# A change to a kernel

A Trainium2 kernel in raw Bass. Each change is traced through the code before it is run; then its result is given, and at the end why.

## The kernel

This version passes the check below. Parts that the changes do not touch are left out, as marked.

~~~python
from contextlib import ExitStack
import concourse.bass as bass
from concourse import mybir
ALU = mybir.AluOpType
ACT = mybir.ActivationFunctionType
F32 = mybir.dt.float32
F32R = mybir.dt.float32r
I8 = mybir.dt.int8
I32 = mybir.dt.int32
AX = mybir.AxisListType
P = 128
SEQ = 256
D = 128
HEADS, DH = 16, 64
PAIRS = HEADS // 2
CH = HEADS * DH
E, DFF = 8, 512
FB = DFF // P
EPS = 1e-5
GT = 512
LOGIT_MIN = -3.5
LEVELS = [16, 8, 4, 2, 1]
MID, S32, S64, S128 = 0, SEQ, SEQ + SEQ // 2, 2 * SEQ
VER = 5 * SEQ // 2
NEG = -3.0e38
def build(nc, x, w_in, w_out, b_in, b_v, cols, alpha, alpha_row, w1, w2, w_router, out):
    T = x.shape[0]
    NT = T // P
    G = T // GT
    TG = GT // P
    NB = GT // SEQ
    outer = ExitStack()
    with outer:
        def sb(name, shape, dt=F32, ctx=outer):
            return ctx.enter_context(nc.sbuf_tensor(name, shape, dt))
        def sem(name, ctx=outer):
            return ctx.enter_context(nc.semaphore(name))
# ... lines 38 to 52 left out
def attention(nc, sb_, sem_, x, w_in, w_out, b_in, b_v, cols, alpha, alpha_row, w1, w2, w_router,
# ... lines 54 to 56 left out
    with ctx:
        def sb(name, shape, dt=F32):
            return sb_(name, shape, dt, ctx)
        def sem(name):
            return sem_(name, ctx)
# ... lines 62 to 65 left out
        STG, CHUNK = 2, 512
# ... lines 67 to 106 left out
        ring = ctx.enter_context(nc.psum_tensor("ring", [P, 2, 512], F32))
        sc = ctx.enter_context(nc.psum_tensor("sc", [P, NB, 2, 512], F32))
        ps_o = ctx.enter_context(nc.psum_tensor("ps_o", [P, 512], F32))
        ps_y = ctx.enter_context(nc.psum_tensor("ps_y", [P, 512], F32))
# ... lines 111 to 161 left out
        FIRST = len(chunks)
# ... lines 163 to 183 left out
        LAST_USES = len(body_uses) + 1
# ... lines 185 to 187 left out
        def use_of(kind, own=True):
            if not own:
                return ahead + start_uses.index(kind)
            return LAST_USES - 1 if kind == ("last_y",) else body_uses.index(kind)
        def full_at(i, g):
            return i // 2 + 1 if g is None else len(start_uses) // 2 + g * (len(body_uses) // 2) + i // 2 + 1
        def read_by(kind, g):
            if kind[0] == "turn_z":
                return xn_raw, g + 1
            if kind[0] == "v":
                return v_ready, 2 * TG * g + kind[1] + 1
            if kind[0] == "turn_y":
                return y_read, 1 + g + 1
            _, p, j = kind
            return (raw_ready, 2 * (PAIRS * g + p) + j + 1) if j < 2 else (gate_ready, PAIRS * g + p + 1)
        block = ctx.enter_context(nc.Block())
        @block.sync
        def _(sp):
            xv = x.rearrange("(t p) d -> p t d", p=P)
            def rows_in(g):
                sp.dma_start(x_all[:, g * TG:(g + 1) * TG, :], xv[:, g * TG:(g + 1) * TG, :])\
                  .then_inc(x0_in if g == 0 else x_loaded, 16)
            rows_in(0)
            small = [(col[:], cols), (bi[:], b_in), (bv[:], b_v.to_broadcast([P, CH])), (al_row, alpha_row),
                     (wr_sb[:], w_router)]
            for n, (src, _, _, c) in enumerate(chunks):
                if n == FIRST:
                    for g in range(1, G):
                        rows_in(g)
                if n in staged and staged.index(n) >= STG:
                    sp.wait_ge(lo_done, staged[staged.index(n) - STG] + 1)
                sp.dma_start(landing[n], src[:, c:c + CHUNK]).then_inc(arrival[n][0], 16)
                if n < len(small):
                    sp.dma_start(*small[n]).then_inc(small_in, 16)
        @block.gpsimd
        def _(pool):
            nc.gpsimd.memset(ident[:], 1.0).then_inc(mask_ready, 1)
            nc.gpsimd.memset(causal, 1.0).then_inc(mask_ready, 1)
            pool.wait_ge(mask_ready, 2)
            nc.gpsimd.affine_select(out=ident[:], in_=ident[:], compare_op=ALU.is_equal, fill=0.0, base=0,
                                    pattern=[[1, P]], channel_multiplier=-1).then_inc(ident_ready, 1)
            for t in (0, 2):
                nc.gpsimd.affine_select(out=causal[:, t, :], in_=causal[:, t, :], compare_op=ALU.is_ge, fill=0.0,
                                        base=0, pattern=[[1, P]], channel_multiplier=-1).then_inc(mask_ready, 1)
            nc.gpsimd.iota(it[:, 0, :], pattern=[[1, P]], base=0, channel_multiplier=0).then_inc(iota_ready, 1)
            nc.gpsimd.iota(it[:, 1, :], pattern=[[0, P]], base=0, channel_multiplier=1).then_inc(iota_ready, 1)
            nc.gpsimd.memset(a_sb[:], 0.0).then_inc(zeros_ready, 1)
            for n, (_, hi, lo, c) in enumerate(chunks):
                h, l = hi[:, c:c + CHUNK], lo[:, c:c + CHUNK]
                if n < FIRST:
                    pool.wait_ge(hi_done, n + 1)
                else:
                    pool.wait_ge(*arrival[n])
                    nc.gpsimd.tensor_copy(h, landing[n]).then_inc(ffn_split, 1)
                    pool.wait_ge(ffn_split, n - FIRST + 1)
                nc.gpsimd.tensor_tensor(l, landing[n], h.bitcast(F32), ALU.subtract).then_inc(lo_done, 1)
        @block.scalar
        def _(act):
            act.dma_start(al[:], alpha).then_inc(al_in, 16)
            def high(n):
                _, hi, _, c = chunks[n]
                act.wait_ge(*arrival[n])
                nc.scalar.activation(hi[:, c:c + CHUNK], landing[n], ACT.Copy).then_inc(hi_done, 1)
            def deviations(g, which):
                act.wait_ge(stats_done, 2 * g + which + 1)
                nc.scalar.activation(std[:], mv[:, :, 1], ACT.Sqrt, bias=eps_col[:, 0:1])\
                  .then_inc(std_done, 1)
            def rows_of(buf, g, t):
                return buf[:, bass.ds(g * TG + t, 1), :].rearrange("p a d -> p (a d)")
            def normalised(dst, src, g, rstd_, shift_):
                act.sem_inc(scale_turn, 1)
                for t in range(TG):
                    last = nc.scalar.activation(dst(t), rows_of(src, g, t), ACT.Identity, bias=shift_[:, t:t + 1],
                                                scale=rstd_[:, t:t + 1])
                return last
            def write_u(g):
                act.wait_ge(scale_ready, 2 * g + 1)
                normalised(lambda t: rows_of(u_all, g, t), x_all, g, rstd, shift).then_inc(u_ready, 1)
            def write_z(g):
                act.wait_ge(scale_ready, 2 * g + 2)
                normalised(lambda t: z[:, t, :], u_all, g, rstd, shift).then_inc(z_ready, 1)
            def filled(i, g):
                act.wait_ge(ring_full[i % 2], full_at(i, g))
                return ring[:, i % 2, :]
            def xn_out(g, i, at):
                src = filled(i, at)
                nc.scalar.activation(xn_hi[:], src, ACT.Identity, bias=col[:, 2:3], scale=col[:, 1:2])
                nc.scalar.activation(xn[:], src, ACT.Identity, bias=col[:, 2:3], scale=col[:, 1:2])\
                  .then_inc(xn_raw, 1)
            def evac_qk(p, g, uses, at):
                for j, dst in enumerate((q_raw, k_raw)):
                    src = filled(uses[j], at)
                    act.wait_ge(ver_ready, 2 * (PAIRS * g + p) + j + 1)
                    nc.scalar.activation(dst[:], src, ACT.Identity, bias=bi[:, j, p:p + 1]).then_inc(raw_ready, 1)
            def evac_gate(p, g, uses, at):
                src = filled(uses[2], at)
                act.wait_ge(og_ready, PAIRS * g + p + 1)
                nc.scalar.activation(gate[:, p % 2, :], src, ACT.Silu, bias=bi[:, 2, p:p + 1])\
                  .then_inc(gate_ready, 1)
            def uses_of(p, own=True):
                return [use_of(("proj", p, j), own) for j in range(3)]
# ... lines 289 to 341 left out
        def _(pe):
            def three(dst, w_hi, w_lo, x_hi, x_lo, start=True, stop=True):
                nc.tensor.matmul(dst, w_hi, x_hi, start=start, stop=False)
                nc.tensor.matmul(dst, w_hi, x_lo, start=False, stop=False)
                return nc.tensor.matmul(dst, w_lo, x_hi, start=False, stop=stop)
            def at(i, before=None):
                if before:
                    pe.wait_ge(*before)
                return ring[:, i % 2, :], ring_full[i % 2]
            def turn(dst, full, src):
                for t in range(TG):
                    mm = nc.tensor.transpose(dst[:, t * P:(t + 1) * P], src[:, t * P:(t + 1) * P], ident[:])
                mm.then_inc(full, 1)
            def value(use, bank):
                dst, full = bank
                h, t = divmod(use, TG)
                rows, c = slice(t * P, (t + 1) * P), slice(h * 512, (h + 1) * 512)
                three(dst, xn_hi[:, rows], xn_lo[:, rows], wi_hi[:, 3, c], wi_lo[:, 3, c]).then_inc(full, 1)
            def proj(p, j, bank):
                dst, full = bank
                c = slice(p * P, (p + 1) * P)
                three(dst, wi_hi[:, j, c], wi_lo[:, j, c], xn_hi[:], xn_lo[:]).then_inc(full, 1)
            z_flat = z[:].rearrange("p t d -> p (t d)")
            def body(g, last, levels):
                R = 1 + len(levels)
                def claim(kind, own=True):
                    i = use_of(kind, own)
                    if i == 0:
                        before = gate_ready, PAIRS * g + 1
                    elif i == 1:
                        before = y_read, g + 1
                    else:
                        before = read_by(body_uses[i - 2], g + 1 if i - 2 >= ahead else g)
                    return at(i, before)
                def diagonal(p, b, r, c0):
                    h = slice(r * DH, (r + 1) * DH)
                    for t in range(2):
                        mm = nc.tensor.matmul(sc[:, b, r, 2 * t * P:2 * t * P + P],
                                              kv[h, p % 2, b, c0 + t * P:c0 + (t + 1) * P],
                                              qv[h, p % 2, b, c0 + t * P:c0 + (t + 1) * P],
                                              start=True, stop=True)
                    return mm
# ... lines 384 to 402 left out
                def finer(p):
                    n = PAIRS * g + p
                    for i, L in enumerate(levels):
                        pe.wait_ge(lv_ready, len(levels) * n + i + 1)
                        for b in range(NB):
                            pe.wait_ge(a_ready, 2 * R * n + 2 * (i + 1) + b + 1)
                            for r in range(2):
                                mm = diagonal(p, b, r, S32)
                            mm.then_inc(sc_done, 1)
# ... lines 412 to 431 left out
                def project_out(p):
                    n = PAIRS * g + p
                    pe.wait_ge(og_ready, 2 + n + 1)
                    three(ps_y[:], wo_hi[:, p, :], wo_lo[:, p, :], og_hi[:], og_lo[:], start=(p == 0),
                          stop=(p == PAIRS - 1)).then_inc(wo_done, 1)
# ... lines 437 to 473 left out
            def groups(levels):
                pe.sem_inc(sc_done, 2 * (1 + len(levels)) + 1)
                with pe.Fori(0, G - 1) as g:
                    body(g, False, levels)
                body(G - 1, True, levels)
            def start_claim(i):
                return at(i, read_by(start_uses[i - 2], 0) if i >= 2 else None)
# ... lines 481 to 487 left out
            for j in range(3):
                pe.wait_ge(lo_done, 2 + j)
                proj(0, j, start_claim(1 + TG + j))
            pe.sem_inc(out_done, 2)
            pe.sem_inc(wo_done, 1)
            pe.wait_ge(narrow_ready, 1)
            small_logit = pe.value_load(narrow[0:1, 0:1], min_val=0, max_val=1)
# ... lines 495 to 499 left out
        def _(dve):
            step = [0]
            def chain(ins):
                step[0] += 1
                ins.then_inc(dve_step, 1)
                dve.wait_ge(dve_step, step[0])
            def rows_of(buf, g, t):
                return buf[:, bass.ds(g * TG + t, 1), :].rearrange("p a d -> p (a d)")
            def moments(src, g, mv_, link):
                dve.sem_inc(norm_turn, 1)
                for t in range(TG):
                    last = nc.vector.bn_stats(stats[:, t, :], rows_of(src, g, t))
                link(last)
                dve.sem_inc(norm_turn, 1)
                for t in range(TG):
                    last = nc.vector.bn_aggr(mv_[:, t, :], stats[:, t, :])
                return last
            def scales(mv_, std_, rstd_, shift_, link):
                link(nc.vector.reciprocal(rstd_[:], std_[:]))
                return nc.vector.scalar_tensor_tensor(out=shift_[:], in0=mv_[:, :, 0], scalar=-1.0, in1=rstd_[:],
                                                      op0=ALU.mult, op1=ALU.mult)
            def rows_a(g, link):
                if link is not chain:
                    dve.wait_ge(z_ready, g)
                moments(x_all, g, mv, link).then_inc(stats_done, 1)
            def rows_b(g, link):
                dve.wait_ge(std_done, 2 * g + 1)
                scales(mv, std, rstd, shift, link).then_inc(scale_ready, 1)
            def rows_c(g, link):
                dve.wait_ge(u_ready, g + 1)
                moments(u_all, g, mv, link).then_inc(stats_done, 1)
            def rows_d(g, link):
                r = bass.ds(g * TG, TG)
                link(nc.vector.tensor_tensor(x_all[:, r, :], x_all[:, r, :], u_all[:, r, :], ALU.add))
                dve.wait_ge(std_done, 2 * g + 2)
                scales(mv, std, rstd, shift, link).then_inc(scale_ready, 1)
            def split_xn(g):
                dve.wait_ge(xn_raw, g + 1)
                nc.vector.tensor_tensor(xn_lo[:], xn[:], xn_hi[:].bitcast(F32), ALU.subtract).then_inc(xn_ready, 1)
            def filled(i, g):
                dve.wait_ge(ring_full[i % 2], full_at(i, g))
                return ring[:, i % 2, :]
            def value_out(use, src):
                h, t = divmod(use, TG)
                c = slice(h * 512, (h + 1) * 512)
                nc.vector.tensor_tensor(v_sb[:, t, c], src, bv[:, c], ALU.add).then_inc(v_ready, 1)
            def doubled(ks):
                for k in ks:
                    a_k = pow_up[:, :, k:k + 1].to_broadcast([P, PAIRS, k])
                    nc.vector.tensor_tensor(pow_up[:, :, k + 1:2 * k + 1], pow_up[:, :, 1:k + 1], a_k, ALU.mult)
                    chain(nc.vector.tensor_tensor(pow_dn[:, :, 128 - 2 * k:128 - k], pow_dn[:, :, 128 - k:128],
                                                  a_k, ALU.mult))
            dve.sem_inc(ver_ready, 2)
            dve.sem_inc(a_ready, 2)
            dve.sem_inc(o_read, 1)
            dve.sem_inc(y_read, 1)
            dve.sem_inc(og_ready, 2)
            nc.vector.memset(eps_col[:], EPS).then_inc(eps_ready, 1)
            nc.vector.memset(pow_up[:, :, 0], 1.0)
# ... lines 559 to 582 left out
            def groups(levels):
                R = 1 + len(levels)
                def decayed(dst, raw, p, odd, tab_mid, tab):
                    def spans(L):
                        return raw[:].rearrange("c (b n o l) -> c b n o l", b=NB, o=2, l=L)[:, :, :, odd, :]
# ... lines 588 to 602 left out
                def up(p, L):
                    return pow_up[:, p:p + 1, 0:L]
                def down(p, L):
                    return pow_dn[:, p:p + 1, P - L:P]
                def versions_q(p, g):
                    n = PAIRS * g + p
                    dve.wait_ge(sc_done, 2 * R * n + 1)
                    dve.wait_ge(raw_ready, 2 * n + 1)
                    decayed(qv, q_raw, p, 1, mid_q, up).then_inc(ver_ready, 1)
                def versions_k(p, g):
                    n = PAIRS * g + p
                    dve.wait_ge(raw_ready, 2 * n + 2)
                    decayed(kv, k_raw, p, 0, mid_k, down).then_inc(ver_ready, 1)
                def versions(p, g):
                    versions_q(p, g)
                    versions_k(p, g)
                def keep(b, i):
                    m = mask[:, i, :, :].rearrange("p t q -> p (t q)").unsqueeze(1)
                    dve.sem_inc(keep_turn, 1)
                    nc.vector.copy_predicated(a_sb[:, b, :, :], m.to_broadcast([P, 2, 3 * P]),
                                              sc[:, b, :, 0:3 * P]).then_inc(a_ready, 1)
                def level(dst, p, tab, L):
                    return nc.vector.tensor_tensor(
                        dst[:, p % 2, :, S32:S32 + SEQ].rearrange("c b (n l) -> c b n l", l=L),
                        dst[:, p % 2, :, MID:MID + SEQ].rearrange("c b (n l) -> c b n l", l=L),
                        tab(p, L).unsqueeze(1).to_broadcast([P, NB, SEQ // L, L]), ALU.mult)
                def masked(p, g):
                    n = PAIRS * g + p
                    for b in range(NB):
                        dve.wait_ge(sc_done, 2 * R + 1 + 2 * R * n + b + 1)
                        dve.wait_ge(out_done, 2 * n + b + 1)
                        keep(b, 0)
                    for i, L in enumerate(levels):
                        level(qv, p, up, L)
                        level(kv, p, down, L).then_inc(lv_ready, 1)
                        for b in range(NB):
                            dve.wait_ge(sc_done, 2 * R + 1 + 2 * R * n + 2 * (i + 1) + b + 1)
                            keep(b, 1 + i)
                def gated(p, g):
                    n = PAIRS * g + p
                    dve.wait_ge(out_done, 2 + 2 * n + 2)
                    dve.wait_ge(gate_ready, n + 1)
                    nc.vector.tensor_tensor(og[:], ps_o[:], gate[:, p % 2, :], ALU.mult).then_inc(o_read, 1)
                    dve.wait_ge(o_read, 1 + n + 1)
                    dve.wait_ge(wo_done, n + 1)
                    nc.vector.tensor_copy(og_hi[:], og[:]).then_inc(og_raw, 1)
                    dve.wait_ge(og_raw, n + 1)
                    nc.vector.tensor_tensor(og_lo[:], og[:], og_hi[:].bitcast(F32), ALU.subtract)\
                      .then_inc(og_ready, 1)
                def first_scores(g):
                    versions_k(0, g)
                    dve.wait_ge(lo_done, FIRST)
                    versions(1, g)
                    value_out(TG, filled(use_of(("v", TG)), g))
                    masked(0, g)
                STEPS = 7
                def body(g, last):
                    done = [0]
                    def link(ins):
                        done[0] += 1
                        ins.then_inc(u_step, 1)
                        dve.wait_ge(u_step, STEPS * g + done[0])
                    for p in range(1, PAIRS):
                        if 2 <= p < PAIRS - 1:
                            versions(p + 1, g)
                        if not last and p in (2, 3, 4, 5):
                            if p == 2:
                                dve.wait_ge(x_loaded, 16 * (G - 1))
                            (rows_a, rows_b, rows_c, rows_d)[p - 2](g + 1, link)
                        masked(p, g)
                        if p < TG:
                            value_out(TG + p, filled(use_of(("v", TG + p)), g))
                        if p == PAIRS - 1 and not last:
                            for t in range(TG):
                                value_out(t, filled(use_of(("v", t), False), g))
                        gated(p, g)
                        if p == PAIRS - 2 and not last:
                            split_xn(g + 1)
                    if not last:
                        versions_q(0, g + 1)
                    src = filled(use_of(("last_y",) if last else ("turn_y",)), g)
                    r = bass.ds(g * TG, TG)
                    nc.vector.tensor_tensor(x_all[:, r, :], src.rearrange("p (t d) -> p t d", t=TG),
                                            x_all[:, r, :], ALU.add).then_inc(y_read, 1)
                    dve.wait_ge(y_read, 1 + g + 1)
                    if not last:
                        first_scores(g + 1)
                    moments(x_all, g, mv3, link).then_inc(stats3_done, 1)
                    if not last:
                        gated(0, g + 1)
                        versions(2, g + 1)
                    dve.wait_ge(std3_done, g + 1)
                    scales(mv3, std3, rstd3, shift3, link).then_inc(scale3_ready, 1)
                    assert done[0] == (2 if last else STEPS), done
                versions_q(0, 0)
                first_scores(0)
                gated(0, 0)
                versions(2, 0)
                with dve.Fori(0, G - 1) as g:
                    body(g, False)
                body(G - 1, True)
            def general_masks():
                nc.vector.tensor_copy(mask[:, 0, :, :], causal)
                nc.vector.memset(mask[:, 1:, 1, :], 0)
                dve.wait_ge(iota_ready, 2)
                apart, test = y_sb[:, 2 * P:3 * P], y_sb[:, 3 * P:4 * P]
                xor = og[:, 3 * P:4 * P].bitcast(I32)
                chain(nc.vector.tensor_tensor(xor, it[:, 0, :], it[:, 1, :], ALU.bitwise_xor))
                chain(nc.vector.tensor_copy(apart, xor))
                for i, L in enumerate(LEVELS):
                    chain(nc.vector.tensor_scalar(test, apart, float(L), None, ALU.is_ge))
                    chain(nc.vector.scalar_tensor_tensor(out=test, in0=apart, scalar=float(2 * L), in1=test,
                                                         op0=ALU.is_lt, op1=ALU.mult))
                    for t in (0, 2):
                        last = nc.vector.tensor_tensor(mask[:, 1 + i, t, :], test, causal[:, t, :], ALU.mult)
                    chain(last)
                chain(nc.vector.tensor_scalar(test, apart, 32.0, None, ALU.is_ge))
                chain(nc.vector.scalar_tensor_tensor(out=test, in0=apart, scalar=0.0, in1=test,
                                                     op0=ALU.is_equal, op1=ALU.add))
                for t in (0, 2):
                    last = nc.vector.tensor_tensor(mask[:, 0, t, :], test, causal[:, t, :], ALU.mult)
                chain(last)
            small_logit = dve.value_load(narrow[0:1, 0:1], min_val=0, max_val=1)
            before_masks = step[0]
            with dve.If(small_logit):
                general_masks()
                groups(LEVELS)
            with dve.Else():
                step[0] = before_masks
                chain(nc.vector.tensor_copy(mask[:, 0, :, :], causal))
                groups([])
def experts(nc, sb_, sem_, out, x_all, u_all, ident, ffn_w, wr_sb, NT, G, TG):
    T = NT * P
    HR = 4
    K = E * FB
    ctx = ExitStack()
    with ctx:
        def sb(name, shape, dt=F32):
            return sb_(name, shape, dt, ctx)
        def sem(name):
            return sem_(name, ctx)
        xt = sb("xt", [P, T])
        xt_hi = sb("xt_hi", [P, T], F32R)
        xt_lo = sb("xt_lo", [P, T], F32R)
        lg = sb("lg", [P, NT, E])
        ex = sb("ex", [P, NT, E])
        cand = sb("cand", [P, NT, E])
        first = sb("first", [P, NT, E])
        second = sb("second", [P, NT, E])
        rest = sb("rest", [P, NT, E])
        red = sb("red", [P, NT])
        rank = sb("rank", [P, E])
        gates = sb("gates", [P, NT, 64], F32R)
        gates_t = sb("gates_t", [64, T], F32R)
        pick_f = sb("pick_f", [64, E, P])
        pick = sb("pick", [64, E, P], F32R)
        h = sb("h", [P, 2, GT])
        h_hi = sb("h_hi", [P, HR, GT], F32R)
        h_lo = sb("h_lo", [P, HR, GT], F32R)
        gb = sb("gb", [P, 2, GT])
        part = sb("part", [P, GT])
        acc = sb("acc", [P, GT])
        ps = ctx.enter_context(nc.psum_tensor("ps", [P, 8, 512], F32))
        Y, GB, TR = 4, 6, 7
        dve_step2 = sem("dve_step2")
        turned = sem("turned")
        xt_ready = sem("xt_ready")
        xt_high_ready = sem("xt_high_ready")
        xt_split = sem("xt_split")
        logits_done = sem("logits_done")
        centred = sem("centred")
        exp_done = sem("exp_done")
        rank_ready = sem("rank_ready")
        pick_ready = sem("pick_ready")
        pick_split = sem("pick_split")
        gates_ready = sem("gates_ready")
        gates_turned = sem("gates_turned")
        gates_t_ready = sem("gates_t_ready")
        h_full = sem("h_full")
        h_act = sem("h_act")
        h_split = sem("h_split")
        y_step = sem("y_step")
        gb_full = sem("gb_full")
        gb_turn = sem("gb_turn")
        gb_ready = sem("gb_ready")
        y_used = sem("y_used")
        acc_step = sem("acc_step")
        acc_turned = sem("acc_turned")
        out_ready = sem("out_ready")
        out_sent = sem("out_sent")
        block = ctx.enter_context(nc.Block())
        @block.sync
        def _(sp):
            ov = out.rearrange("(t p) d -> p t d", p=P)
            for g in range(G):
                sp.wait_ge(out_ready, g + 1)
                sp.dma_start(ov[:, g * TG:(g + 1) * TG, :], x_all[:, g * TG:(g + 1) * TG, :]).then_inc(out_sent, 16)
            sp.wait_ge(out_sent, 16 * G)
        @block.gpsimd
        def _(pool):
            for e in range(E):
                last = nc.gpsimd.memset(rank[:, e:e + 1], float(E - e))
            last.then_inc(rank_ready, 1)
            nc.gpsimd.memset(pick_f[:], 1.0).then_inc(pick_ready, 1)
            pool.wait_ge(pick_ready, 1)
            for k in range(2):
                rows = slice(32 * k, 32 * k + 32)
                nc.gpsimd.affine_select(out=pick_f[rows, :, :], in_=pick_f[rows, :, :], compare_op=ALU.is_equal,
                                        fill=0.0, base=0, pattern=[[-1, E], [0, P]],
                                        channel_multiplier=1).then_inc(pick_ready, 1)
        LAG = 2
        AHEAD_PE, AHEAD = 4, 6
        @block.scalar
        def _(act):
            def xt_high(g):
                nc.scalar.activation(xt_hi[:, g * GT:(g + 1) * GT], ps[:, g, :], ACT.Copy).then_inc(xt_high_ready, 1)
            for g in range(G):
                act.wait_ge(turned, g + 1)
                if g == 0:
                    xt_high(g)
                nc.scalar.activation(xt[:, g * GT:(g + 1) * GT], ps[:, g, :], ACT.Copy).then_inc(xt_ready, 1)
            act.wait_ge(centred, 1)
            nc.scalar.activation(ex[:], lg[:], ACT.Exp).then_inc(exp_done, 1)
            def block_out(k, g):
                n = K * g + k
                k = k % K
                act.wait_ge(h_full, n + 1)
                act.wait_ge(h_split, n + 1)
                nc.scalar.activation(h[:, k % 2, :], ps[:, k % HR, :], ACT.Silu).then_inc(h_act, 1)
                act.wait_ge(y_step, n + 1)
                nc.scalar.activation(h_hi[:, k % HR, :], ps[:, k % HR, :], ACT.Silu).then_inc(h_act, 1)
            def gates_out(m):
                act.wait_ge(gb_full, m + 1)
                act.wait_ge(y_used, m + 1)
            def expert_gates(k, g):
                e = k % K // FB
                gates_out(E * g + k // FB)
                nc.scalar.activation(gb[:, e % 2, :], ps[:, GB, :], ACT.Copy).then_inc(gb_ready, 1)
            for k in range(HR):
                block_out(k, 0)
            for g in range(G):
                act.wait_ge(gates_turned, g + 1)
                nc.scalar.activation(gates_t[:, g * GT:(g + 1) * GT], ps[0:64, (GB, TR)[g % 2], :], ACT.Copy)\
                  .then_inc(gates_t_ready, 1)
            act.sem_inc(gb_ready, 1)
            for k in range(HR, AHEAD):
                block_out(k, 0)
            expert_gates(FB - 1, 0)
            def body(g, last):
                for k in range(AHEAD, K if last else K + AHEAD):
                    block_out(k, g)
                    if k % FB == FB - 1:
                        expert_gates(k, g)
            with act.Fori(0, G - 1) as g:
                body(g, False)
            body(G - 1, True)
        @block.tensor
        def _(pe):
            def three(dst, w_hi, w_lo, x_hi, x_lo, start=True, stop=True):
                nc.tensor.matmul(dst, w_hi, x_hi, start=start, stop=False)
                nc.tensor.matmul(dst, w_hi, x_lo, start=False, stop=False)
                return nc.tensor.matmul(dst, w_lo, x_hi, start=False, stop=stop)
            def cols(g):
                return bass.ds(g * GT, GT)
            def hidden(k, g):
                g = g + k // K
                k = k % K
                e, f = divmod(k, FB)
                three(ps[:, k % HR, :], ffn_w[0][:, e, f, :], ffn_w[1][:, e, f, :], xt_hi[:, cols(g)],
                      xt_lo[:, cols(g)]).then_inc(h_full, 1)
            def spread_gates(k, g):
                g = g + k // K
                e = k % K // FB
                pe.wait_ge(gb_ready, E * g + e + 1)
                pe.sem_inc(gb_turn, 1)
                nc.tensor.matmul(ps[:, GB, :], pick[:, e, :], gates_t[:, cols(g)], start=True, stop=True)\
                  .then_inc(gb_full, 1)
            def back(k, g):
                g = g + k // K
                k = k % K
                e, f = divmod(k, FB)
                if f == 0:
                    pe.wait_ge(y_used, E * g + e + 1)
                pe.wait_ge(h_split, 2 + K * g + k + 1)
                three(ps[:, Y + e % 2, :], ffn_w[2][:, e, f, :], ffn_w[3][:, e, f, :], h_hi[:, k % HR, :],
                      h_lo[:, k % HR, :], start=(f == 0), stop=(f == FB - 1)).then_inc(y_step, 1)
            for g in range(G):
                for t in range(TG):
                    mm = nc.tensor.transpose(ps[:, g, t * P:(t + 1) * P], u_all[:, g * TG + t, :], ident[:])
                mm.then_inc(turned, 1)
            for g in range(G):
                pe.wait_ge(xt_ready, g + 1)
                for t in range(g * TG, (g + 1) * TG):
                    mm = nc.tensor.matmul(ps[:, TR, t * E:(t + 1) * E], xt[:, t * P:(t + 1) * P], wr_sb[:],
                                          start=True, stop=True)
            mm.then_inc(logits_done, 1)
            pe.sem_inc(y_step, HR)
            pe.wait_ge(xt_split, 1)
            for k in range(LAG):
                hidden(k, 0)
            for k in range(LAG):
                hidden(k + LAG, 0)
                back(k, 0)
            pe.wait_ge(gates_ready, 1)
            for g in range(G):
                if g >= 2:
                    pe.wait_ge(gates_t_ready, g - 1)
                for t in range(TG):
                    mm = nc.tensor.transpose(ps[0:64, (GB, TR)[g % 2], t * P:(t + 1) * P],
                                             gates[:, g * TG + t, :].bitcast(F32), ident[:])
                mm.then_inc(gates_turned, 1)
            for k in range(LAG, AHEAD_PE):
                hidden(k + LAG, 0)
                back(k, 0)
            pe.wait_ge(gates_t_ready, G)
            pe.wait_ge(pick_split, 1)
            spread_gates(FB - 1, 0)
            pe.wait_ge(xt_split, G)
            def body(g, last):
                for k in range(AHEAD_PE, K if last else K + AHEAD_PE):
                    if k + LAG < K or not last:
                        hidden(k + LAG, g)
                        if (k + LAG) % FB == FB - 1:
                            spread_gates(k + LAG, g)
                    back(k, g)
                pe.wait_ge(acc_step, E * (g + 1))
                for t in range(TG):
                    mm = nc.tensor.transpose(ps[:, TR, t * P:(t + 1) * P], acc[:, t * P:(t + 1) * P], ident[:])
                mm.then_inc(acc_turned, 1)
            with pe.Fori(0, G - 1) as g:
                body(g, False)
            body(G - 1, True)
        @block.vector
        def _(dve):
            step = [0]
            def chain(ins):
                step[0] += 1
                ins.then_inc(dve_step2, 1)
                dve.wait_ge(dve_step2, step[0])
            dve.wait_ge(rank_ready, 1)
            nc.vector.memset(gates[:].bitcast(F32), 0.0)
            dve.wait_ge(pick_ready, 3)
            nc.vector.tensor_copy(pick[:], pick_f[:]).then_inc(pick_split, 1)
            def split_xt(g):
                cols = slice(g * GT, (g + 1) * GT)
                dve.wait_ge(xt_ready, g + 1)
                if g == 0:
                    dve.wait_ge(xt_high_ready, 1)
                else:
                    chain(nc.vector.tensor_copy(xt_hi[:, cols], xt[:, cols]))
                nc.vector.tensor_tensor(xt_lo[:, cols], xt[:, cols], xt_hi[:, cols].bitcast(F32), ALU.subtract)\
                  .then_inc(xt_split, 1)
            def low(k, g):
                n = K * g + k
                k = k % K
                dve.wait_ge(h_act, 2 * n + 2)
                nc.vector.tensor_tensor(h_lo[:, k % HR, :], h[:, k % 2, :], h_hi[:, k % HR, :].bitcast(F32),
                                        ALU.subtract).then_inc(h_split, 1)
            dve.sem_inc(h_split, 2)
            dve.sem_inc(y_used, 2)
            split_xt(0)
            def wide(a):
                return a[:].unsqueeze(2).to_broadcast([P, NT, E])
            ranks = rank[:].unsqueeze(1).to_broadcast([P, NT, E])
            def largest(src, hot):
                chain(nc.vector.tensor_reduce(red[:], src, AX.X, ALU.max))
                chain(nc.vector.tensor_tensor(cand[:], src, wide(red), ALU.is_equal))
                chain(nc.vector.tensor_tensor(cand[:], cand[:], ranks, ALU.mult))
                chain(nc.vector.tensor_reduce(red[:], cand[:], AX.X, ALU.max))
                chain(nc.vector.tensor_tensor(hot[:], cand[:], wide(red), ALU.is_equal))
            dve.wait_ge(logits_done, 1)
            logits = ps[:, TR, 0:NT * E].rearrange("p (t e) -> p t e", e=E)
            chain(nc.vector.tensor_reduce(red[:], logits, AX.X, ALU.max))
            nc.vector.tensor_tensor(lg[:], logits, wide(red), ALU.subtract).then_inc(centred, 1)
            dve.wait_ge(centred, 1)
            largest(lg[:], first)
            low(0, 0)
            chain(nc.vector.scalar_tensor_tensor(out=rest[:], in0=first[:], scalar=NEG, in1=lg[:], op0=ALU.mult,
                                                 op1=ALU.add))
            largest(rest[:], second)
            low(1, 0)
            chain(nc.vector.tensor_tensor(first[:], first[:], second[:], ALU.add))
            dve.wait_ge(exp_done, 1)
            chain(nc.vector.tensor_tensor(first[:], first[:], ex[:], ALU.mult))
            chain(nc.vector.tensor_reduce(red[:], first[:], AX.X, ALU.add))
            chain(nc.vector.reciprocal(red[:], red[:]))
            chain(nc.vector.tensor_tensor(first[:], first[:], wide(red), ALU.mult))
            chain(nc.vector.tensor_copy(gates[:, :, 0:E], first[:]))
            nc.vector.tensor_tensor(gates[:, :, 32:32 + E], first[:], gates[:, :, 0:E].bitcast(F32),
                                    ALU.subtract).then_inc(gates_ready, 1)
            for k in range(2, HR):
                low(k, 0)
            for g in range(1, G):
                split_xt(g)
            for k in range(HR, AHEAD):
                low(k, 0)
            def gather(g, e):
                m = E * g + e
                dve.wait_ge(y_step, HR + FB * (m + 1))
                dve.wait_ge(gb_ready, 1 + m + 1)
                y = ps[:, Y + e % 2, :]
                if e == 0:
                    nc.vector.tensor_tensor(acc[:], y, gb[:, e % 2, :], ALU.mult).then_inc(y_used, 1)
                    dve.wait_ge(y_used, 2 + m + 1)
                    dve.sem_inc(acc_step, 1)
                else:
                    nc.vector.tensor_tensor(part[:], y, gb[:, e % 2, :], ALU.mult).then_inc(y_used, 1)
                    dve.wait_ge(y_used, 2 + m + 1)
                    nc.vector.tensor_tensor(acc[:], acc[:], part[:], ALU.add).then_inc(acc_step, 1)
                    dve.wait_ge(acc_step, m + 1)
            def body(g, last):
                for k in range(AHEAD, K if last else K + AHEAD):
                    low(k, g)
                    if k % FB == AHEAD % FB:
                        gather(g, (k - AHEAD) // FB)
                if last:
                    gather(g, E - 1)
                dve.wait_ge(acc_turned, g + 1)
                rows = bass.ds(g * TG, TG)
                nc.vector.tensor_tensor(x_all[:, rows, :], ps[:, TR, :].rearrange("p (t d) -> p t d", t=TG),
                                        x_all[:, rows, :], ALU.add).then_inc(out_ready, 1)
            with dve.Fori(0, G - 1) as g:
                body(g, False)
            body(G - 1, True)
def kernel(**inputs):
    import numpy as np
    import concourse.bacc as bacc
    from concourse.bass_utils import run_bass_kernel_spmd
    a = {k.replace("L0_attn_", "").replace("L0_ffn_", ""): np.asarray(v) for k, v in inputs.items()}
    by_channel = lambda v: v.reshape(PAIRS, P).T
    arrays = {
        "x": a["x"].reshape(-1, D),
        "w_in": np.concatenate([a[n].T for n in ("WQ", "WK", "Wg", "WV")], axis=1),
        "w_out": a["WO"].T.reshape(PAIRS, P, D).transpose(1, 0, 2).reshape(P, CH),
        "b_in": np.stack([by_channel(a[n]) for n in ("bQ", "bK", "bg")], axis=1),
        "b_v": a["bV"].reshape(1, CH),
        "cols": np.stack([a["bO"], a["ln_gamma"], a["ln_beta"]], axis=1),
        "alpha": by_channel(a["alpha_logit"].reshape(-1)),
        "alpha_row": a["alpha_logit"].reshape(1, CH),
        "w1": a["W1"].transpose(2, 0, 1).reshape(D, E * DFF),
        "w2": a["W2"].reshape(E, D, FB, P).transpose(3, 0, 2, 1).reshape(P, E * DFF),
        "w_router": a["Wr"].T,
    }
    arrays = {f"in_{k}": np.ascontiguousarray(v) for k, v in arrays.items()}
    nc = bacc.Bacc("TRN2", target_bir_lowering=False, num_devices=1)
    args = [nc.dram_tensor(n, v.shape, mybir.dt.from_np(v.dtype), kind="ExternalInput").ap()
            for n, v in arrays.items()]
    out = nc.dram_tensor("out_0", arrays["in_x"].shape, F32, kind="ExternalOutput").ap()
    build(nc, *args, out)
    r = run_bass_kernel_spmd(nc, [arrays], core_ids=[0])
    return r.results[0]["out_0"].reshape(a["x"].shape)
~~~

## The check

Each version is built for the chip and then run in the instruction-level simulator with its race detector on. The run must end, and the outputs must be finite and agree with the reference within bounds. A version can fail by a data race, a semaphore race, a deadlock, NaN or inf, wrong values, a read of memory that it has not written, or a refusal by the build. The simulator fills memory that was never written with NaN and refuses most reads of bytes that still belong to an earlier tile.

## Change 1, to the kernel above

~~~diff
--- before.py
+++ after.py
@@ -810,7 +810,7 @@
                 nc.gpsimd.affine_select(out=pick_f[rows, :, :], in_=pick_f[rows, :, :], compare_op=ALU.is_equal,
                                         fill=0.0, base=0, pattern=[[-1, E], [0, P]],
                                         channel_multiplier=1).then_inc(pick_ready, 1)
-        LAG = 2
+        LAG = 3
         AHEAD_PE, AHEAD = 4, 6
         @block.scalar
         def _(act):
@@ -890,17 +890,19 @@
                 for t in range(TG):
                     mm = nc.tensor.transpose(ps[:, g, t * P:(t + 1) * P], u_all[:, g * TG + t, :], ident[:])
                 mm.then_inc(turned, 1)
+            pe.sem_inc(y_step, HR)
+            pe.wait_ge(xt_split, 1)
+            for k in range(LAG):
+                pe.wait_ge(xt_ready, k + 1)
+                hidden(k, 0)
             for g in range(G):
                 pe.wait_ge(xt_ready, g + 1)
                 for t in range(g * TG, (g + 1) * TG):
                     mm = nc.tensor.matmul(ps[:, TR, t * E:(t + 1) * E], xt[:, t * P:(t + 1) * P], wr_sb[:],
                                           start=True, stop=True)
             mm.then_inc(logits_done, 1)
-            pe.sem_inc(y_step, HR)
-            pe.wait_ge(xt_split, 1)
-            for k in range(LAG):
-                hidden(k, 0)
-            for k in range(LAG):
+            EARLY = 2
+            for k in range(EARLY):
                 hidden(k + LAG, 0)
                 back(k, 0)
             pe.wait_ge(gates_ready, 1)
@@ -911,7 +913,7 @@
                     mm = nc.tensor.transpose(ps[0:64, (GB, TR)[g % 2], t * P:(t + 1) * P],
                                              gates[:, g * TG + t, :].bitcast(F32), ident[:])
                 mm.then_inc(gates_turned, 1)
-            for k in range(LAG, AHEAD_PE):
+            for k in range(EARLY, AHEAD_PE):
                 hidden(k + LAG, 0)
                 back(k, 0)
             pe.wait_ge(gates_t_ready, G)
~~~

### Trace

1. The diff, hunk by hunk.
 - `LAG = 2` becomes 3: it shifts `hidden(k + LAG, ·)` and `spread_gates(k + LAG, ·)` on the PE, so banks `ps[:, k % HR]` and GB, and `h_full`, `gb_full`, `gb_ready`.
 - The `y_step` preload, the `xt_split` wait and hidden(0..2) move ahead of the logits, each hidden behind a new `xt_ready` wait. `EARLY = 2` bounds the first hidden/back loop.
 - The second prelude loop starts at `EARLY`.

2. Block coverage. The prelude issues hidden 0, 1, 2, then k=0..3 gives 3, 4, 5, 6. The body starts at `AHEAD_PE` = 4 with hidden(7). A non-last body ends at k=35 with hidden(38), which is block 6 of the next group, and the next body again starts at 7. The last body stops at hidden(31) through `k + LAG < K`. No block is skipped or doubled. Backs are 0, 1 (EARLY), 2, 3, then 4 onwards, as before.

3. Do the early hidden writes hit banks ACT still reads? Transposes of `u_all` fill bank g. ACT copies bank g to `xt` and then increments `xt_ready`. hidden(k) for k=0,1,2 writes bank k after `xt_ready` k+1, so bank k has been read. Bank 0 is also read by `xt_high`; `xt_split` ≥ 1 comes after DVE's `dve.wait_ge(xt_high_ready, 1)`. ACT may be reading bank 2 while bank 0 is written; the Trainium skill's PSUM page makes the collision unit bank × quadrant, so these are apart. hidden(3) follows the logits loop, which waited for `xt_ready` G.

4. Can `xt_ready` reach 3? It reaches G, and `T // GT` is not printed as a number. The passing code has `if g >= 2: pe.wait_ge(gates_t_ready, g - 1)`, written for G above 2, and four hidden banks next to `Y = 4` suit G = 4. The shape itself is unseen, which leaves a small residue.

5. Operands of the early matmuls: `xt_hi`, `xt_lo` columns 0..511 are written before `xt_split` 1. All prelude hiddens have g=0, so no later columns are needed; `pe.wait_ge(xt_split, G)` still stands before the body. `xt_split` 1 depends on `xt_ready`, `xt_high_ready`, `rank_ready` and `pick_ready`, none of them on logits, so the moved wait has no cycle.

6. Bank reuse with three ahead: hidden(k+3) overwrites the bank of block k-1. back(k-1), issued just before, waited `h_split` ≥ 2+(k-1)+1. For hidden(4): back(0) waits 3, that is low(0), which waits `h_act` 2, after both Silu reads of bank 0. Middle: hidden(20) at k=17 follows back(16). Last: hidden(38) at k=35 follows back(34). Bank 2 is read out by then.

7. Does the start deadlock? ACT sits on `centred` until logits are done; the PE reaches the logits without any block_out. Then hidden(3), back(0): ACT exp, block_out(0) with `h_split` 1 ≤ 2, `y_step` 1 ≤ 4; DVE runs low(0) after `largest`. back(1) needs low(1), whose block_out(1) has the preload too. Block_out(2) and (3) need `h_split` 3, 4, met by those lows. `gates_ready` follows low(1). ACT then serves `gates_turned`, while DVE's low(2), low(3) release back(2), back(3).

8. The `y_step` preload is a sequencer increment placed before every back in PE order; ACT's waits for 1 to 4 can only be met by it first, since back(0) needs ACT's output.

9. Gate spreading now happens at k=4e, one step earlier. Expert 1 at k=4 waits `gb_ready` 2: the `sem_inc`, plus `expert_gates(3, 0)`, which needs `gb_full` 1, issued in the prelude, and block_out(5), which needs hidden(5) and back(1). Expert 2 at k=8 waits 3: `expert_gates(7)` needs block_out(7): hidden(7) at k=4, low(5), back(3). Across groups, k=32 waits 8(g+1)+1, after block_out(31): hidden(31) came at k=28 and back(27) earlier; its `y_used` 8 needs gather(5), at DVE k=26. The same wait orders ACT's GB read before the overwrite.

10. Tail: `acc_step` 8 needs gather(7) after low(34); block_out(34) needs hidden(34), issued at k=31, and back(30). ACT runs to block_out(37), with hidden(37) at k=34. `acc_turned` then follows. TR's logits were read before `gates_ready`.

11. Weighing: nothing traced fails. The riskiest new access is hidden(0..2) writing transposed banks before the logits, closed by `pe.wait_ge(xt_ready, k + 1)` with `xt_split`. The remaining doubt is the unprinted G. The forecast is a pass.

Verdict before the run: it passes the check (chance of passing: 90 in 100).

### Result

The version passed the check.

## Why change 1 passed

A near version failed with a data race:

~~~text
PsumBankConflict: PSUM bank conflict (core 0): PE WRITE(ps) and the earlier Activation READ(ps) both use PSUM bank 1, partitions 0-31, and nothing orders them: the earlier instruction is Activation instruction #184 and engine PE is only synchronized with Activation instructions through #183.
Prior Instruction I-7004 : ACT Activation wait:S[turned]>=2 out=[dt.float32@xt_set+512:[[2048, 128], [1, 512]]] in=[dt.float32@ps_set+512:[[4096, 128], [1, 512]], 0, 1, 0] func=ActivationFunctionType.Copy  update:S[xt_ready]++1
[cut]
~~~

From that version to this one:

~~~diff
--- before.py
+++ after.py
@@ -894,4 +894,5 @@
             pe.wait_ge(xt_split, 1)
             for k in range(LAG):
+                pe.wait_ge(xt_ready, k + 1)
                 hidden(k, 0)
             for g in range(G):
~~~

The easiest place to break is the moved prelude. `hidden(k, 0)` writes `ps[:, k % HR, :]`, which is banks 0, 1 and 2. ACT is still copying the turned rows out of those same banks into `xt`.

In the earlier kernel the logits loop stood first, and its `pe.wait_ge(xt_ready, g + 1)` covered every bank. After the move, `pe.wait_ge(xt_split, 1)` proves only that bank 0 was read: `split_xt(0)` waits for `xt_ready` 1 and `xt_high_ready` 1. The added `pe.wait_ge(xt_ready, k + 1)` covers banks 1 and 2, since ACT's copy of bank g raises `xt_ready` to g + 1.

The near version lacks only that line. Its message says PE is synchronized through Activation #183, while #184, which waits `turned>=2` and updates `xt_ready`, reads bank 1. The PE instruction is cut; it is likely the first matmul of `hidden(1, 0)`.

The deciding rule, that a PE write and an ACT read of one bank must be ordered, comes from the message. The Trainium skill's PSUM page agrees: such a pair in one bank and quadrant at the same time raises `PSUM_COLLISION`. Neither version was run on a chip.

`LAG = 3` holds because `hidden(k + 3)` reuses the bank of block k - 1, and `back(k - 1)` has already waited `h_split`.

The trace in hindsight. The forecast was right. Step 3 decided it, with step 11 naming the line `pe.wait_ge(xt_ready, k + 1)`; this is the same line whose absence fails in the near version. 

Step 4 rested on inference for G, which the printed code does not number. The message settles it: the `xt` row stride of 2048 gives T = 2048, so G = 2048 / 512 = 4 and `xt_ready` reaches 4, enough for the waits up to 3.

The pass also fits steps 7, 9 and 10 on the absence of a deadlock.

To carry over. When matmuls move ahead of a loop whose waits also protected their PSUM banks, check for each bank that some remaining or added wait covers the last read of that bank; a wait that proves bank 0 free need not prove bank 1 free, as `pe.wait_ge(xt_split, 1)` does not here.
